# A change to a kernel

A Trainium2 kernel in raw Bass. Each change is traced through the code before it is run; then its result is given, and at the end why.

## The inputs

The reference program's inputs, by name, type and shape:

~~~text
L0_attn_x: float32 [8, 256, 128]
L0_attn_gamma: float32 [1, 1, 128]
L0_attn_beta: float32 [1, 1, 128]
L0_attn_w_qkv: float32 [128, 384]
L0_attn_w_out: float32 [128, 128]
L0_attn_b_out: float32 [128]
L0_ffn_Wr: float32 [8, 128]
L0_ffn_br: float32 [8]
L0_ffn_W1: float32 [8, 512, 128]
L0_ffn_b1: float32 [8, 512]
L0_ffn_W2: float32 [8, 128, 512]
L0_ffn_b2: float32 [8, 128]
L0_ffn_ln_w: float32 [128]
L0_ffn_ln_b: float32 [128]
L0_c: float32 [8, 128]
L0_wmod: float32 [128, 768]
L1_attn_weight_qkv: float32 [128, 384]
L1_attn_out_w: float32 [128, 128]
L1_attn_out_b: float32 [128]
L1_ffn_rW: float32 [128, 8]
L1_ffn_rb: float32 [8]
L1_ffn_W1: float32 [8, 128, 512]
L1_ffn_b1: float32 [8, 512]
L1_ffn_W2: float32 [8, 512, 128]
L1_ffn_b2: float32 [8, 128]
L1_ffn_sW1: float32 [2, 128, 512]
L1_ffn_sb1: float32 [2, 512]
L1_ffn_sW2: float32 [2, 512, 128]
L1_ffn_sb2: float32 [2, 128]
L1_c: float32 [8, 128]
L1_wmod: float32 [128, 768]
~~~

## The kernel

This version passes the check below. Parts that the changes do not touch are left out, as marked.

~~~python
from contextlib import ExitStack
import concourse.bass as bass
from concourse import mybir
F32 = mybir.dt.float32
F16 = mybir.dt.float16
I32 = mybir.dt.int32
U32 = mybir.dt.uint32
ALU = mybir.AluOpType
ACT = mybir.ActivationFunctionType
AX_X = mybir.AxisListType.X
PE = mybir.EngineType.PE
SCALAR = mybir.EngineType.Activation
P = 128
D = 128
B = 8
N = 256
GB = 2
G = B // GB
T = GB * N
TT = T // P
# ... lines 21 to 41 left out
ROWS0 = ("ca1", "sa", "ga", "gab", "cb1", "sb", "gblw", "gblb")
ROWS1 = ("ga", "gab", "cb1", "sb", "gb")
NR0, NR1 = len(ROWS0), len(ROWS1)
PLAN = (
    (-4, 0, "b2_high, x_stats 0 0, late_rows, x_stats 0 1, x_rstd 0 0, gate_rows, late_sa, x_rstd 0 1, "
            "late_mods, split_hi 0, split_hi 1, split_hi 2, rows_store0, modulate_tok 0 0, modulate_tok 0 1, "
            "h_stats 0 0, h_stats 0 1, h_rstd 0 0, late_ca, h_rstd 0 1, normalise 0 0, normalise 0 1, "
            "turn_hn 0 0, gate_rows1, turned_hn 0 0, turn_hn 0 1, keys 0 0, turned_hn 0 1, values 0 0, "
            "keys 0 1, rows_store1, values 0 1, key_max 0 0, base 0 0, exp_keys 0 0, copy_v 0 0, "
            "turn_keys 0 0, copy_e 0 0, key_sums 0 0, key_max 0 1, context 0 0, base 0 1, exp_keys 0 1, "
# ... lines 52 to 63 left out
            "x_gblb 0 1, x_rstd 0 2, x_stats 0 3, split_hi 13, gather 0 0 1, modulate_tok 0 2"),
    (-2, 0, "x_rstd 0 3, gather 0 0 2, h_stats 0 2, gather 0 0 3, modulate_tok 0 3, h_rstd 0 2, gather 0 0 4, "
            "normalise 0 2"),
    (-2, 3, "h_stats 0 3"),
    (0, 1, "gather 0 0 5, turn_hn 0 2, h_rstd 0 3, split_lo 11"),
    (1, 0, "turned_hn 0 2"),
    (1, 1, "split_lo 12, next_weights 11, gather 0 0 6, normalise 0 3, next_weights 12, gather 0 0 7, "
            "split_lo 13, turn_hn 0 3, next_weights 13, keys 0 2, gather 0 0 8, turned_hn 0 3, values 0 2, "
            "key_max 0 2, split_hi 14, gather 0 0 9, base 0 2, keys 0 3, exp_keys 0 2, values 0 3, "
# ... lines 73 to 75 left out
    (2, 1, "gather 0 0 11, base 0 3"),
# ... lines 77 to 130 left out
    (30, 2, "add_ffn 0 1, x_rstd 1 0"),
# ... lines 132 to 135 left out
    (33, 2, "x_rstd 1 1, cast_h 1 0"),
    (34, 1, "base 1 0, scatter 0 1 4, bands0 1 0, normalise 1 1"),
    (34, 2, "scatter 0 1 5, low0 1 0, turn_hn 1 1"),
    (35, 0, "turned_hn 1 1"),
    (35, 1, "scatter 0 1 6, sum0 1 0, cast_h 1 1, scatter 0 1 7, base 1 1, bands0 1 1, copy_q 1 0"),
# ... lines 141 to 186 left out
    (60, 2, "x_rstd 1 2, add_ffn 0 3"),
# ... lines 188 to 191 left out
    (63, 2, "x_rstd 1 3, turn_hn 1 2, gather 1 0 7, normalise 1 3, turned_hn 1 2, turn_hn 1 3, gather 1 0 8, "
            "cast_h 1 2, turned_hn 1 3, base 1 2, bands0 1 2, gather 1 0 9, low0 1 2, cast_h 1 3"),
    (63, 3, "base 1 3"),
# ... lines 195 to 292 left out
def build(nc, dram, out):
    with ExitStack() as ctx:
# ... lines 295 to 299 left out
        def sem(name):
            if name not in sems:
                sems[name] = ctx.enter_context(nc.semaphore(name))
            return sems[name]
# ... lines 304 to 315 left out
        X = sb("X", [P, B * N // P, D])
# ... lines 317 to 319 left out
        rows = sb("rows", [P, 2, 2 * GB, NR0, D])
# ... lines 321 to 349 left out
        hn = [sb(f"hn{p}", [P, TT, D]) for p in range(2)]
# ... lines 351 to 411 left out
        h_tok = [flat(bufc[p], 2 * T, [TT, D]) for p in range(2)]
        ctxm = [flat(bufc[p], 3 * T, [GB, D]) for p in range(2)]
        ctxw = [flat(bufc[p], 3 * T + GB * D, [GB, D]) for p in range(2)]
        qctx = [flat(bufq[p], 0, [GB, D]) for p in range(2)]
# ... lines 416 to 432 left out
        outwb = [hn[p][:, 0:GB, :] for p in range(2)]
# ... lines 434 to 441 left out
        def tiles(g):
            return slice(g * TT, (g + 1) * TT)
# ... lines 444 to 449 left out
        def rowg(l, g, name):
            r = rows[:, g // 2, (g % 2) * GB:(g % 2 + 1) * GB, kind(l, name), :]
            return r.unsqueeze(2).broadcast_to([P, GB, TT // GB, D])
        def rowb(l, g, name):
            return rows[:, g // 2, (g % 2) * GB:(g % 2 + 1) * GB, kind(l, name), :]
        def by_batch(a):
            return a.rearrange("p (b t) d -> p b t d", b=GB)
# ... lines 457 to 464 left out
        def nth(l, g):
            return l * G + g + 1
# ... lines 467 to 505 left out
        def rows_sem(l, g):
            return sem(f"rows_in{l}{g // 2}")
        def whole_program(steps):
# ... lines 509 to 517 left out
            do("setup")
# ... lines 519 to 543 left out
        def _(sp):
# ... lines 545 to 555 left out
            def setup():
                at = 2 * B + 2 * D
                sp.dma_start(modin[:, 0:at], dram["modin"][:, 0:at]).then_inc(sem("modin_in0"), 16)
                sp.dma_start(X[:, 0:HT, :], dram["x"][:, 0:HT, :]).then_inc(sem("x_in0"), 16)
# ... lines 560 to 569 left out
                sp.dma_start(X[:, HT:2 * HT, :], dram["x"][:, HT:2 * HT, :]).then_inc(sem("x_in1"), 16)
# ... lines 571 to 579 left out
                             ).then_inc(sem("rows_out0"), 16)
                sp.wait_ge(sem("rows_out0"), 16)
# ... lines 582 to 616 left out
            def out_store(l, g):
                if l:
                    sp.wait_ge(sem("x_out"), g + 1)
                    sp.dma_start(out[:, tiles(g), :], X[:, tiles(g), :]).then_inc(sem("out_done"), 16)
            def finish():
                sp.wait_ge(sem("out_done"), 16 * G)
            whole_program({"setup": setup, "rows_store0": rows_store0, "rows_store1": rows_store1, "next_weights": next_weights, "x_rows": x_rows, "next_rows": next_rows, "y_load": y_load,
                           "out_store": out_store, "finish": finish})
        @block.tensor
        def _(pe):
# ... lines 627 to 643 left out
            def setup():
# ... lines 645 to 660 left out
            def turn_hn(l, g):
                pe.wait_ge(sem("hn"), nth(l, g))
                transposes(bank[g % 2][0], lambda t: hn[g % 2][:, t, :], sem("hn_turned"))
# ... lines 664 to 690 left out
                mm(bank[g % 2][0][:, 0:GB * D], wqT, ctxw[g % 2].rearrange("p b d -> p (b d)")).then_inc(sem("qctx_ready"), 1)
# ... lines 692 to 694 left out
                    pe.wait_ge(sem("qctx"), nth(l, g))
# ... lines 696 to 703 left out
            def turn_h(l, g):
                pe.wait_ge(sem("h2_tok"), nth(l, g))
                transposes(bank[g % 2][0], lambda t: hn[g % 2][:, t, :], sem("h_turned"))
# ... lines 707 to 874 left out
            whole_program({
                "setup": setup, "late_rows": late_rows, "late_mods": late_mods, "turn_hn": turn_hn, "keys": keys, "values": values, "turn_keys": turn_keys,
# ... lines 877 to 883 left out
        def _(act):
# ... lines 885 to 890 left out
            def setup():
# ... lines 892 to 1001 left out
            whole_program({
                "setup": setup, "b2_high": b2_high, "late_sa": late_sa, "split_hi": split_hi, "turned_hn": turned_hn, "exp_keys": exp_keys, "copy_v": copy_v,
# ... lines 1004 to 1007 left out
        def _(dve):
            V = nc.vector
            chain = [0]
            def link(ins):
                chain[0] += 1
                ins.then_inc(sem("vector_chain"), 1)
                dve.wait_ge(sem("vector_chain"), chain[0])
# ... lines 1015 to 1021 left out
            def rows_from(h):
                dve.wait_ge(sem("sa_ready"), h + 1)
                src = row_bank(4 * h + 2)[:, :].rearrange("p (b k d) -> p b k d", b=2, k=2)
                V.tensor_scalar(rows[:, h, 2:4, 0, :], src[:, :, 1, :], 1.0, None, ALU.add)
                V.tensor_copy(rows[:, h, 2:4, 1, :], src[:, :, 0, :]).then_inc(sem("ca_made"), 1)
            def gates(l):
# ... lines 1028 to 1033 left out
                for n, g in enumerate((modr[:, 2, :], modr[:, 5, :])):
                    V.tensor_scalar(signr[:, 2 * l + n, :], g, 0.0, 2.0, ALU.is_ge, ALU.mult)
                    last = V.tensor_scalar(magr[:, 2 * l + n, :], g, -1.0, None, ALU.mult)
# ... lines 1037 to 1041 left out
                link(V.scalar_tensor_tensor(out=signr[:, both, :], in0=signr[:, both, :], scalar=1.0, in1=magr[:, both, :],
                                            op0=ALU.subtract, op1=ALU.mult))
                if l == 0:
                    dve.wait_ge(sem("bvec_in"), 16)
                    V.tensor_copy(rowc[:, 2, :], signr[:, 0, :])
                    V.tensor_tensor(rowc[:, 3, :], signr[:, 0, :], bvec[:, 0, :], ALU.mult)
                    V.tensor_scalar(rowc[:, 4, :], modr[:, 4, :], 1.0, None, ALU.add)
                    V.tensor_copy(rowc[:, 5, :], modr[:, 3, :])
                    V.tensor_tensor(rowc[:, 6, :], signr[:, 1, :], bvec[:, 1, :], ALU.mult)
                    V.tensor_tensor(rowc[:, 7, :], signr[:, 1, :], bvec[:, 2, :], ALU.mult).then_inc(sem("rows_made0"), 1)
                else:
                    V.tensor_copy(rowc1[:, 0, :], signr[:, 2, :])
                    V.tensor_tensor(rowc1[:, 1, :], signr[:, 2, :], bvec[:, 3, :], ALU.mult)
                    V.tensor_scalar(rowc1[:, 2, :], modr[:, 4, :], 1.0, None, ALU.add)
                    V.tensor_copy(rowc1[:, 3, :], modr[:, 3, :])
                    V.tensor_copy(rowc1[:, 4, :], signr[:, 3, :]).then_inc(sem("rows_made1"), 1)
            def setup():
                dve.wait_ge(sem("exp_c"), 1)
                link(V.tensor_scalar(sig[:, :], sig[:, :], 1.0, None, ALU.add))
                link(V.reciprocal(sig[:, :], sig[:, :]))
                V.tensor_tensor(silu[:, :], sig[:, :], modin[:, 0:2 * B], ALU.mult).then_inc(sem("silu"), 1)
# ... lines 1063 to 1070 left out
            def gate_rows1():
                dve.wait_ge(sem("mod_cols"), 1)
                gates(1)
                dve.wait_ge(sem("vecs_in"), 16)
                col_ps = pY[:, 3 * D:4 * D]
                gate, sign = sig[:, 0:B], sig[:, B:2 * B]
                V.tensor_scalar(cols[:, 1, :], col_ps[:, B:2 * B], 1.0, None, ALU.add)
                V.tensor_copy(cols[:, 0, :], col_ps[:, 0:B])
                V.tensor_scalar(sign, col_ps[:, 2 * B:3 * B], 0.0, 2.0, ALU.is_ge, ALU.mult)
                link(V.tensor_scalar(gate, col_ps[:, 2 * B:3 * B], -1.0, None, ALU.mult))
                link(V.scalar_tensor_tensor(out=gate, in0=col_ps[:, 2 * B:3 * B], scalar=0.25, in1=gate, op0=ALU.max, op1=ALU.max))
                link(V.scalar_tensor_tensor(out=gate, in0=sign, scalar=1.0, in1=gate, op0=ALU.subtract, op1=ALU.mult))
                V.tensor_scalar(cols[:, 2, :], gate, 1.0 / NSH, None, ALU.mult)
                link(V.tensor_tensor(sb2[:, 1:2], vecs[:, 2:3], vecs[:, 3:4], ALU.add))
                link(V.tensor_scalar(sb2[:, 0:1], sb2[:, 1:2], 1.0 / NSH, None, ALU.mult))
                V.tensor_scalar(cols[:, 3, :], gate, sb2[:, 0:1], None, ALU.mult).then_inc(sem("cols_made"), 1)
            def split_lo(n):
                dve.wait_ge(sem("w1_hi"), n + 1)
                V.scalar_tensor_tensor(out=w1[:, n, 1, :], in0=stage[:, n % STG, :], scalar=WSCALE, in1=w1[:, n, 0, :],
                                       op0=ALU.mult, op1=ALU.subtract).then_inc(sem("w1_lo"), 1)
            def x_stats(l, g):
                if l or g >= 2:
                    dve.wait_ge(sem("logits"), nth(l, g) - 2)
                if l:
                    dve.wait_ge(sem("x_ffn"), g + 1)
                else:
                    dve.wait_ge(sem(f"x_in{g // 2}"), 16)
                stats(lambda t: X[:, g * TT + t, :], g % 2, "x_mv")
            def modulate(l, g, o, scale, shift, done):
                p = g % 2
                for t in range(TT):
                    last = V.scalar_tensor_tensor(out=o[:, t:t + 1, :], in0=X[:, g * TT + t:g * TT + t + 1, :],
                                                  scalar=mv[p][:, t, 0:1], in1=row(l, g, scale, t),
                                                  op0=ALU.subtract, op1=ALU.mult)
                link(last)
                for t in range(TT):
                    last = V.scalar_tensor_tensor(out=o[:, t:t + 1, :], in0=o[:, t:t + 1, :], scalar=rstd[p][:, t:t + 1],
                                                  in1=row(l, g, shift, t), op0=ALU.mult, op1=ALU.add)
                last.then_inc(sem(done), 1)
            def modulate_tok(l, g):
                dve.wait_ge(sem("x_rstd"), nth(l, g))
                dve.wait_ge(sem("sa_made"), g // 2 + 1)
                dve.wait_ge(sem("ca_made"), g // 2 + 1)
                modulate(l, g, h_tok[g % 2], "ca1", "sa", "h_tok")
            def h_stats(l, g):
                dve.wait_ge(sem("h_tok"), nth(l, g))
                stats(lambda t: h_tok[g % 2][:, t, :], g % 2, "h_mv")
            def normalise(l, g):
                p = g % 2
                if l:
                    dve.wait_ge(sem("x_rstd"), nth(l, g))
                else:
                    dve.wait_ge(sem("h_rstd"), nth(l, g))
                for t in range(TT):
                    src = X[:, g * TT + t, :] if l else h_tok[p][:, t, :]
                    last = V.tensor_scalar(hn[p][:, t, :], src, mv[p][:, t, 0:1], rstd[p][:, t:t + 1], ALU.subtract, ALU.mult)
                last.then_inc(sem("hn"), 1)
            def key_max(l, g):
                p = g % 2
                dve.wait_ge(sem("k_ready"), nth(l, g))
                V.tensor_reduce(negmax[p][:, 0:GB], bank[p][1][:, :].rearrange("p (b n) -> p b n", b=GB), AX_X, ALU.max,
                                negate=True).then_inc(sem("negmax"), 1)
            def key_sums(l, g):
                p = g % 2
                dve.wait_ge(sem("exp_done"), nth(l, g))
                link(V.reciprocal(rsum[p][:, 0:GB], esum[p][:, 0:GB]))
                V.tensor_scalar(rsum_s[p][:, 0:GB], rsum[p][:, 0:GB], float(DH) ** -0.5, None,
                                ALU.mult).then_inc(sem("rsum_s"), 1)
            def mask_context(l, g):
                p = g % 2
                dve.wait_ge(sem("ctx_ready"), nth(l, g))
                dve.wait_ge(sem("consts"), 1)
                V.tensor_tensor(ctxm[p], bank[p][0][:, 0:GB * D].rearrange("p (b d) -> p b d", d=D),
                                heads[:, :].unsqueeze(1).broadcast_to([P, GB, D]), ALU.mult).then_inc(sem("ctxm"), 1)
            def scale_context(l, g):
                p = g % 2
                dve.wait_ge(sem("ctxw_ready"), nth(l, g))
                dve.wait_ge(sem("rsum_s"), nth(l, g))
                for b in range(GB):
                    last = V.tensor_scalar(ctxw[p][:, b, :], tc(bank[p][1], b), rsum_s[p][:, b:b + 1], None, ALU.mult)
                last.then_inc(sem("ctxw"), 1)
            def copy_qctx(l, g):
                p = g % 2
                dve.wait_ge(sem("qctx_ready"), nth(l, g))
                V.tensor_tensor(qctx[p], bank[p][0][:, 0:GB * D].rearrange("p (b d) -> p b d", d=D), rowb(l, g, "ga"),
                                ALU.mult).then_inc(sem("qctx"), 1)
            def add_att(l, g):
                p = g % 2
                dve.wait_ge(sem("proj_ready"), nth(l, g))
                dve.wait_ge(sem("x_base"), nth(l, g))
                if l == 0:
                    V.tensor_tensor(X[:, tiles(g), :], bank[p][1][:, :].rearrange("p (t d) -> p t d", d=D), X[:, tiles(g), :],
                                    ALU.add).then_inc(sem("x_att"), 1)
                else:
                    dve.wait_ge(sem("rsum"), g + 1)
                    for t in range(TT):
                        last = V.scalar_tensor_tensor(out=X[:, g * TT + t, :], in0=tc(bank[p][1], t), scalar=rsum[p][:, t:t + 1],
# ... lines 1168 to 1173 stand in the diff
                if l == 0:
                    dve.wait_ge(sem("hn"), nth(l, g))
                    V.tensor_tensor(by_batch(h_tok[p]), by_batch(h_tok[p]), rowg(l, g, "ga"), ALU.mult)
                    link(V.tensor_tensor(x, x, rowg(l, g, "gab"), ALU.add))
                    V.tensor_tensor(x, x, by_batch(h_tok[p]), ALU.add).then_inc(sem("x_base"), 1)
                else:
                    V.tensor_tensor(x, x, rowg(l, g, "gab"), ALU.add).then_inc(sem("x_base"), 1)
            def x_gblb(l, g):
                if l == 0:
                    x = by_batch(X[:, tiles(g), :])
                    dve.wait_ge(sem("h2_tok"), nth(l, g))
                    V.tensor_tensor(x, x, rowg(l, g, "gblb"), ALU.add).then_inc(sem("x_gblb"), 1)
            def gate_w(l, g):
                dve.wait_ge(sem("hn_turned"), nth(l, g))
                dve.wait_ge(sem("outw_in"), 16)
                V.tensor_tensor(outwb[g % 2], outwT[:, :].unsqueeze(1).broadcast_to([P, GB, D]), rowb(l, g, "ga"),
                                ALU.mult).then_inc(sem("outwb"), 1)
            def cast_h(l, g):
                dve.wait_ge(sem("hnT"), nth(l, g))
                V.tensor_copy(h16[g % 2], hnT[g % 2][:, :]).then_inc(sem("h16"), 1)
            def copy_q(l, g):
                dve.wait_ge(sem("sum_ready0"), g + 1)
                V.tensor_scalar(qT[g % 2], bank[g % 2][0][:, :], float(D) ** -0.5, None, ALU.mult).then_inc(sem("q_done"), 1)
            def copy_k(l, g):
                dve.wait_ge(sem("sum_ready1"), g + 1)
                V.tensor_copy(kT[g % 2], bank[g % 2][0][:, :]).then_inc(sem("k_done"), 1)
            def score_max(l, g):
                p = g % 2
                dve.wait_ge(sem("scores"), g + 1)
                for b in range(GB):
                    last = V.tensor_reduce(negmax[p][:, 2 * b:2 * b + 2], bank[p][b][:, :].rearrange("p (j n) -> p j n", j=2),
                                           AX_X, ALU.max, negate=True)
                last.then_inc(sem("negmax"), 1)
            def score_sums(l, g):
                dve.wait_ge(sem("exp_done"), nth(l, g))
                V.reciprocal(rsum[g % 2][:, :], esum[g % 2][:, :]).then_inc(sem("rsum"), 1)
            def copy_prob_v(l, g):
                p = g % 2
                dve.wait_ge(sem("prob_turned"), g + 1)
                V.tensor_copy(probT[p][:, 1, :, :].rearrange("p k n -> p (k n)"), bank[p][1][:, :]).then_inc(sem("probT_v"), 1)
            def x2_stats(l, g):
                dve.wait_ge(sem("x_att"), nth(l, g))
                stats(lambda t: X[:, g * TT + t, :], g % 2, "x2_mv")
            def modulate2(l, g):
                p = g % 2
                dve.wait_ge(sem("x2_rstd"), nth(l, g))
                dve.wait_ge(rows_sem(l, g), 16)
                modulate(l, g, hn[p], "cb1", "sb", "h2_tok")
            def split_h(l, g):
                p = g % 2
                dve.wait_ge(sem("h2_tok"), nth(l, g))
                if l:
                    dve.wait_ge(sem(f"x_rows0{g // 2}"), 32)
                else:
                    dve.wait_ge(sem(f"rows_out{g // 2}"), 16)
                hi, lo = (hsplit[:, g // 2, in_half(g), k * D:(k + 1) * D] for k in range(2))
                link(V.tensor_copy(hi, hn[p][:, :, :]))
                V.tensor_tensor(lo, hn[p][:, :, :], hi, ALU.subtract).then_inc(sem("h2_split"), 1)
            def split_xt(l, g):
                if l:
                    p = g % 2
                    dve.wait_ge(sem("hT"), nth(l, g))
                    V.tensor_tensor(xT[p][:, 1, :], hT[p], xT[p][:, 0, :], ALU.subtract).then_inc(sem("xT"), 1)
            def route_top(l, h):
                dve.wait_ge(sem("logits"), nth(l, 2 * h + 1))
                dve.wait_ge(sem("br_in"), 16)
                dve.wait_ge(sem("route_consts"), 1)
                for p in range(2):
                    last = V.tensor_tensor(lg[:, p * TT:(p + 1) * TT, :],
                                           bank[p][1][:, 0:TT * NE].rearrange("p (t e) -> p t e", e=NE),
                                           br[:, l * NE:(l + 1) * NE].unsqueeze(1).broadcast_to([P, TT, NE]), ALU.add)
                link(last)
                for t in range(HT):
                    last = V.max(top[:, t, :], lg[:, t, :])
                link(last)
                V.tensor_tensor(gap[:, :], top[:, :, 0], top[:, :, 1], ALU.subtract).then_inc(sem("gap"), 1)
                for t in range(HT):
                    last = V.max_index(topi[:, t, :], top[:, t, :], lg[:, t, :])
                link(last)
                link(V.tensor_copy(topf[:, :, :], topi[:, :, 0:2]))
# ... lines 1254 to 1257 left out
                V.tensor_tensor(sel[:, :, :], hot[:, 0, :, :], hot[:, 1, :, :], ALU.add).then_inc(sem("route"), 1)
            def route_weights(l, h):
# ... lines 1260 to 1265 left out
                V.tensor_scalar(p0, th[:, :], 0.5, 0.5, ALU.mult, ALU.add)
                V.tensor_scalar(drop, th[:, :], -1.0, None, ALU.mult).then_inc(sem("pw"), 1)
            def place(l, h):
# ... lines 1269 to 1272 left out
                V.tensor_tensor(ranked[:, :, :].rearrange("p (k t) e -> p k (t e)", k=2), hots,
                                o[:, 64:64 + HT * NE].unsqueeze(1).broadcast_to([P, 2, HT * NE]), ALU.mult)
                link(V.tensor_scalar(nb_raw[:, :], o[:, 128:128 + NE], float(P - 1), None, ALU.add))
                V.tensor_reduce(rank_f[:, :], ranked[:, :, :], AX_X, ALU.add)
                link(V.tensor_scalar(nb[:, :], nb_raw[:, :], 7, None, ALU.arith_shift_right))
                V.tensor_copy(rank_i[:, :], rank_f[:, :])
                link(V.tensor_tensor_scan(out=ends[:, :], data0=ones8[:, :], data1=nb[:, :], initial=0.0,
                                          op0=ALU.mult, op1=ALU.add))
# ... lines 1281 to 1287 left out
                link(V.tensor_tensor(started[:, :, :].rearrange("p (k t) e -> p k (t e)", k=2).rearrange(
                                         "p k (t e) -> p (k t) e", e=NE),
                                     hot[:, :, :, :].rearrange("p k t e -> p (k t) e"),
                                     starts[:, :].unsqueeze(1).broadcast_to([P, n, NE]), ALU.mult))
                V.tensor_reduce(eidf[:, :], past[:, :, :], AX_X, ALU.add)
                link(V.tensor_reduce(first_b[:, :], started[:, :, :], AX_X, ALU.add))
                V.tensor_scalar(eid[:, h, 0:NB], eidf[:, :], float(NE - 1), None, ALU.min).then_inc(sem("eid"), 1)
                link(V.tensor_tensor(block_f[:, :], first_b[:, :], block_i[:, :], ALU.add))
                link(V.tensor_tensor(in_col[:, :, :], iotab[:, :].unsqueeze(1).broadcast_to([P, n, NB]),
                                     block_f[:, :].unsqueeze(2).broadcast_to([P, n, NB]), ALU.is_equal))
                V.tensor_tensor(in_col[:, :, :], in_col[:, :, :],
                                tokens[:, :, :].rearrange("p k t -> p (k t)").unsqueeze(2).broadcast_to([P, n, NB]),
                                ALU.mult).then_inc(sem("placed"), 1)
            def indices(l, h):
                o = bank[1][1][:, 192:192 + NB]
                dve.wait_ge(sem("inverted"), nth_half(l, h))
                V.tensor_scalar(x_raw[:, :], o, float(HT * P - 1), None, ALU.add)
                V.tensor_scalar(second[:, h, :], o, float(HT * P), None, ALU.is_gt)
                link(V.scalar_tensor_tensor(out=eidf[:, :], in0=o, scalar=0.0, in1=spare[:, :], op0=ALU.is_equal, op1=ALU.mult))
                V.tensor_tensor(y_at[:, h, :], eidf[:, :], o, ALU.add)
                V.tensor_scalar(x_at[:, h, :], x_raw[:, :], HT * P - 1, None, ALU.bitwise_and).then_inc(sem("x_at"), 1)
            def turned_x(l, h, i):
# ... lines 1310 to 1320 left out
                link(V.tensor_tensor(w, drop, second[:, h, i:i + n], ALU.mult))
                V.tensor_tensor(w, w, p0, ALU.add).then_inc(sem("wt"), 1)
                V.tensor_copy(xsT[:, ck % 2, 0:size], pT16[:, 0:size]).then_inc(sem("xsT"), 1)
            def keep_y(u, l, h, i):
# ... lines 1325 to 1330 left out
                for b in range(n):
                    last = V.tensor_scalar(ysb[:, ck % 2 * CH + b, :], tc(pY, b), wt[:, ck % 3, b:b + 1], None, ALU.mult)
                last.then_inc(sem("y_kept"), 1)
            def combine(l, g):
# ... lines 1335 to 1337 left out
                link(V.tensor_tensor(y0, y0, y1, ALU.add))
                if l == 0:
                    for k in range(2):
                        last = V.tensor_tensor(y0, y0, hsplit[:, h, in_half(g), k * D:(k + 1) * D], ALU.add)
                        if k == 0:
                            link(last)
                else:
                    last = V.tensor_tensor(by_batch(y0), by_batch(y0), rowg(l, g, "gb"), ALU.mult)
                last.then_inc(sem("z"), 1)
            def z_stats(l, g):
                if l == 0:
                    dve.wait_ge(sem("z"), nth(l, g))
                    stats(lambda t: yg[:, g % 2, 0, t, :], g % 2, "z_mv")
            def add_ffn(l, g):
                p = g % 2
                z = yg[:, p, 0, :, :]
                if l == 0:
                    dve.wait_ge(sem("z_rstd"), nth(l, g))
                    dve.wait_ge(sem("x_gblb"), nth(l, g))
                    for t in range(TT):
                        last = V.scalar_tensor_tensor(out=z[:, t:t + 1, :], in0=z[:, t:t + 1, :], scalar=mv[p][:, t, 0:1],
                                                      in1=row(l, g, "gblw", t), op0=ALU.subtract, op1=ALU.mult)
                    link(last)
                    for t in range(TT):
                        last = V.scalar_tensor_tensor(out=X[:, g * TT + t, :], in0=z[:, t, :], scalar=rstd[p][:, t:t + 1],
                                                      in1=X[:, g * TT + t, :], op0=ALU.mult, op1=ALU.add)
                    last.then_inc(sem("x_ffn"), 1)
                else:
                    dve.wait_ge(sem("z"), nth(l, g))
                    dve.wait_ge(sem("shared_done"), g + 1)
                    V.tensor_tensor(X[:, tiles(g), :], X[:, tiles(g), :], z, ALU.add).then_inc(sem("x_out"), 1)
            def shared_add(g):
                dve.wait_ge(sem("s_turned"), g + 1)
                dve.wait_ge(sem("x2_rstd"), nth(1, g))
                V.tensor_tensor(X[:, tiles(g), :], acc_t(g)[:, :].rearrange("p (t d) -> p t d", d=D), X[:, tiles(g), :],
                                ALU.add).then_inc(sem("shared_done"), 1)
            whole_program({
                "setup": setup, "gate_rows": gate_rows, "late_ca": late_ca, "gate_rows1": gate_rows1, "split_lo": split_lo, "x_stats": x_stats,
                "modulate_tok": modulate_tok, "h_stats": h_stats, "base": base, "gate_w": gate_w,
                "normalise": normalise, "key_max": key_max, "key_sums": key_sums, "mask_context": mask_context,
                "scale_context": scale_context, "copy_qctx": copy_qctx, "add_att": add_att, "cast_h": cast_h,
                "copy_q": copy_q, "copy_k": copy_k, "score_max": score_max, "score_sums": score_sums,
                "copy_prob_v": copy_prob_v, "x2_stats": x2_stats, "modulate2": modulate2, "split_h": split_h,
                "split_xt": split_xt, "route_top": route_top, "route_weights": route_weights, "place": place,
                "indices": indices, "turned_x": turned_x, "keep_y": keep_y, "combine": combine, "z_stats": z_stats,
                "add_ffn": add_ffn, "x_gblb": x_gblb, "shared_add": shared_add})
        @block.gpsimd
        def _(pool):
            O = nc.gpsimd
            chain = [0]
            def link(ins):
                chain[0] += 1
                ins.then_inc(sem("pool_chain"), 1)
                pool.wait_ge(sem("pool_chain"), chain[0])
            def rstd_of(name, which=0):
                def step(l, g):
                    if name != "z" or l == 0:
                        p = g % 2
                        pool.wait_ge(sem(name + "_mv"), nth(l, g))
                        link(O.tensor_tensor(veps[p][:, :], mv[p][:, :, 1], eps[:, which, :], ALU.add))
                        O.tensor_tensor(rstd[p][:, :], veps[p][:, :], neghalf[:, :], ALU.pow).then_inc(sem(name + "_rstd"), 1)
                return step
            def setup():
                O.memset(eps[:, 0, :], LN_EPS)
                O.memset(eps[:, 1, :], LN_EPS_FFN)
                O.memset(neghalf[:, :], -0.5)
                O.memset(ones8[:, :], 1.0)
                O.memset(b2r[:, :], 0.0)
                O.memset(wmid[:, :], 0.0)
                O.memset(wband[:, :, :], 0.0)
                link(O.memset(ident[:, :], 0.0))
                link(O.affine_select(out=ident[:, :], in_=ident[:, :], compare_op=ALU.not_equal, fill=1.0, base=0,
                                     pattern=[[-1, P]], channel_multiplier=1))
                link(O.memset(heads[:, :], 0.0))
                for h in range(D // DH):
                    s = slice(h * DH, (h + 1) * DH)
                    link(O.memset(heads[s, s], 1.0))
                O.tensor_copy(ident16[:, :], ident[:, :]).then_inc(sem("consts"), 1)
                pool.wait_ge(sem("consts"), 1)
                O.tensor_tensor(pick[:, :, :], ident[:, 0:2 * NE].unsqueeze(2).broadcast_to([P, 2 * NE, P]),
                                ident[:, BAND:BAND + 2 * NE].unsqueeze(2).broadcast_to([P, 2 * NE, P]), ALU.add
                                ).then_inc(sem("pick_made"), 1)
                O.iota(iota8[:, :], [[1, NE]], base=0, channel_multiplier=0, allow_small_or_imprecise_dtypes=True)
                O.iota(iotab[:, :], [[1, NB]], base=0, channel_multiplier=0, allow_small_or_imprecise_dtypes=True)
                O.iota(iotar[:, :], [[1, P]], base=0, channel_multiplier=0, allow_small_or_imprecise_dtypes=True)
                O.iota(spare[:, :], [[P, NB]], base=1 + 2 * HT * P, channel_multiplier=1, allow_small_or_imprecise_dtypes=True)
                O.iota(tokens[:, :, :], [[HT * P, 2], [1, HT]], base=1, channel_multiplier=HT, allow_small_or_imprecise_dtypes=True)
# ... lines 1425 to 1430 stand in the diff
                    pool.wait_ge(sem("x_at"), nth_half(l, h))
                    pool.wait_ge(sem(f"x_rows{l}{h}"), 32)
                if starts_chunk(i) and ck >= 2:
                    pool.wait_ge(sem("xsT"), ck - 1)
                if l:
                    pool.wait_ge(sem("up"), unit_of(l, h, i) - AHEAD)
                O.indirect_dma_start(out=xrow[:, ck % 2 * CH + PLACE[i], :], out_offset=None, in_=xtok[l][h],
                                     in_offset=bass.IndirectOffsetOnAxis(ap=x_at[:, h, i:i + 1], axis=0)
                                     ).then_inc(sem(f"xs_in{ck % 2}"), 16)
            def scatter(l, h, i):
                ck = chunk_no(l, h, i)
                if starts_chunk(i):
                    pool.wait_ge(sem("y_kept"), ck + 1)
                O.indirect_dma_start(out=ytok[l][h], out_offset=bass.IndirectOffsetOnAxis(ap=y_at[:, h, i:i + 1], axis=0),
# ... lines 1445 to 1451 stand in the diff
    import numpy as np
    import concourse.bacc as bacc
    from concourse.bass_utils import run_bass_kernel_spmd
    v = {k: np.asarray(a) for k, a in inputs.items()}
    l0 = {k[3:]: a for k, a in v.items() if k.startswith("L0_")}
    l1 = {k[3:]: a for k, a in v.items() if k.startswith("L1_")}
    def by_chunk(b):
        return b.reshape(-1, FC, P).transpose(2, 0, 1).reshape(P, -1)
    def down(w):
        return w.reshape(-1, FC, P, D).transpose(0, 2, 1, 3).reshape(-1, P, F)
    w_qkv = l0["attn_w_qkv"]
    arrays = {
        "x": l0["attn_x"].reshape(-1, P, D).transpose(1, 0, 2),
        "modin": np.concatenate([l0["c"].T, l1["c"].T, l0["wmod"], l1["wmod"]], axis=1),
        "bvec": np.stack([l0["attn_b_out"], l0["ffn_ln_w"], l0["ffn_ln_b"], l1["attn_out_b"]]),
        "br": np.concatenate([l0["ffn_br"], l1["ffn_rb"]]),
        "vecs": np.concatenate([l0["attn_gamma"].reshape(D, 1), l0["attn_beta"].reshape(D, 1), l1["ffn_sb2"].T,
                                by_chunk(l0["ffn_b1"]), by_chunk(l1["ffn_b1"]), by_chunk(l1["ffn_sb1"])], axis=1),
        "att0": np.concatenate([w_qkv[:, D:2 * D], w_qkv[:, 2 * D:], l0["attn_w_out"], w_qkv[:, :D].T,
                                l0["ffn_Wr"].T, l1["ffn_rW"]], axis=1),
        "att1": np.concatenate([l1["attn_weight_qkv"], l1["attn_out_w"].T], axis=1),
        "b2": np.concatenate([l0["ffn_b2"], l1["ffn_b2"]]),
        "w1": np.concatenate([l0["ffn_W1"].transpose(0, 2, 1), l1["ffn_W1"], l1["ffn_sW1"]]),
        "w2": np.concatenate([down(l0["ffn_W2"].transpose(0, 2, 1)), down(l1["ffn_W2"]), down(l1["ffn_sW2"])]),
    }
    arrays = {f"in_{n}": np.ascontiguousarray(arrays[n]) for n in INPUTS}
    nc = bacc.Bacc("TRN2", target_bir_lowering=False, num_devices=1)
    dram = {n: nc.dram_tensor(f"in_{n}", arrays[f"in_{n}"].shape, F32, kind="ExternalInput").ap() for n in INPUTS}
    out = nc.dram_tensor("out", (P, B * N // P, D), F32, kind="ExternalOutput").ap()
    build(nc, dram, out)
    r = run_bass_kernel_spmd(nc, [arrays], core_ids=[0])
    return r.results[0]["out"].transpose(1, 0, 2).reshape(B, N, D)
~~~

## The check

Each version is built for the chip and then run in the instruction-level simulator with its race detector on. The run must end, and the outputs must be finite and agree with the reference within bounds. A version can fail by a data race, a semaphore race, a deadlock, NaN or inf, wrong values, a read of memory that it has not written, or a refusal by the build. The simulator fills memory that was never written with NaN and refuses most reads of bytes that still belong to an earlier tile.

## Change 1, to the kernel above

~~~diff
--- before.py
+++ after.py
@@ -1168,6 +1168,8 @@
                                                       in1=X[:, g * TT + t, :], op0=ALU.mult, op1=ALU.add)
                     last.then_inc(sem("x_att"), 1)
             def base(l, g):
+                if l == 0 and g < 2:
+                    return
                 p = g % 2
                 x = by_batch(X[:, tiles(g), :])
                 dve.wait_ge(rows_sem(l, g), 16)
@@ -1425,6 +1427,16 @@
                 link(O.memset(ones1[:, :], 1.0))
                 O.affine_select(out=below[:, :], in_=ones16, compare_op=ALU.is_gt, fill=0.0, base=0,
                                 pattern=[[1, P]], channel_multiplier=-1).then_inc(sem("route_consts"), 1)
+            def base(l, g):
+                if l == 0 and g < 2:
+                    x = by_batch(X[:, tiles(g), :])
+                    h = by_batch(h_tok[g])
+                    pool.wait_ge(rows_sem(l, g), 16)
+                    pool.wait_ge(sem("h_tok"), nth(l, g))
+                    link(O.tensor_tensor(x, x, rowg(l, g, "gab"), ALU.add))
+                    pool.wait_ge(sem("hn"), nth(l, g))
+                    link(O.tensor_tensor(h, h, rowg(l, g, "ga"), ALU.mult))
+                    O.tensor_tensor(x, x, h, ALU.add).then_inc(sem("x_base"), 1)
             def gather(l, h, i):
                 ck = chunk_no(l, h, i)
                 if i == 0:
@@ -1445,7 +1457,7 @@
                                      in_=ysb[:, ck % 2 * CH + PLACE[i], :], in_offset=None
                                      ).then_inc(sem(f"y_out{ck % 2}"), 16)
             whole_program({
-                "setup": setup, "x_rstd": rstd_of("x"), "h_rstd": rstd_of("h"),
+                "setup": setup, "base": base, "x_rstd": rstd_of("x"), "h_rstd": rstd_of("h"),
                 "x2_rstd": rstd_of("x2"), "z_rstd": rstd_of("z", 1), "gather": gather, "scatter": scatter})
 INPUTS = ("modin", "x", "bvec", "br", "vecs", "att0", "att1", "b2", "w1", "w2")
 def kernel(**inputs):
~~~

### Trace

1. Hunks in order.
 - Vector `base(l, g)` gains `if l == 0 and g < 2: return`. Gone for (0,0) and (0,1): the wait on `rows_sem(l, g)`, the wait on `hn`, three operations on `h_tok[p]` and `X[:, tiles(g), :]`, one `vector_chain` link, and the `x_base` increment.
 - GpSimd gains `base(l, g)`: waits on `rows_in00` and `h_tok`, adds `gab` into X, waits on `hn`, multiplies `h_tok[g]` by `ga`, adds into X, increments `x_base`. It uses two `pool_chain` links.
 - The GpSimd step table gains `"base": base`.

2. Legality of the new operands. X and `rows` come from `sb`, so they are SBUF. `h_tok[g]` is a view of `bufc[g]`, whose allocation line is left out. `by_batch` gives [128, 2, 2, 128] and `rowg` gives [128, 2, 2, 128] with one zero step, which is three free dimensions. These are the operands the Vector version had, and elementwise `tensor_tensor` on GpSimd works on SBUF. `kind(0, "ga")` and `kind(0, "gab")` name entries of `ROWS0`. No PSUM operand appears, so nothing is refused on that ground.

3. Inside the new GpSimd step. `x += gab` is linked, `h *= ga` is linked, and then `x += h` reads both. Each link waits for its own instruction through `chain[0]`. The Trainium skill's page on the GPSIMD engine warns that consecutive Pool instructions are not a barrier between cores; both dependencies here carry a semaphore wait, so both are covered.

4. Does the early `x += gab` overtake a reader of X? `x_stats(0, g)` and the first loop of `modulate` read those tiles. The second loop ends in `last.then_inc(sem(done), 1)` with `done` = `h_tok`, after `link(last)` of the first. GpSimd waits `h_tok` >= 1 for g=0 and >= 2 for g=1. That wait closes the hazard on X.

5. Does `h *= ga` overtake a reader of `h_tok`? `h_stats` and `normalise` read it on Vector; `normalise` increments `hn` on its last instruction. GpSimd waits `hn` >= 1, then >= 2. Closed for both values of g.

6. The next writer of `h_tok[0]` is `modulate_tok 0 2`. Before it, `add_att(0, 0)` on Vector executed `dve.wait_ge(sem("x_base"), nth(l, g))`, with value 1. The printed plan has `x_gblb 0 1` ahead of `modulate_tok 0 2`; it waits for `h2_tok` 2, which comes after `x_att` 2, so both GpSimd increments are seen by then. `h_tok[1]` follows in the same way.

7. Is `x_base` now met by increments from two engines? GpSimd raises it to 1, then 2; Vector `base 0 2` raises it to 3. `base 0 2` comes after `modulate_tok 0 2` in the plan, thus after Vector observed 2 in `add_att 0 1`. The value 3 cannot be mixed with the earlier ones. No semaphore race shows.

8. Deadlock? At `base 0 0` GpSimd has issued `x_rstd 0 0`, `x_rstd 0 1`, `h_rstd 0 0` and `h_rstd 0 1`. Its waits need `modulate_tok 0 0`, `normalise 0 0` and the SP row load after `rows_store0`, all earlier in the plan. `base 0 1` needs `normalise 0 1`, also earlier. `whole_program` is partly left out, but step names such as `setup` are already shared by engines. No cycle appears.

9. Waits that left with the removed block. Vector lost `dve.wait_ge(rows_sem(l, g), 16)` for g=0 and g=1. Which other Vector reads of `rows` relied on it? `modulate_tok` reads `ca1` and `sa`, guarded by `sa_made` and `ca_made`. `modulate2` has its own `dve.wait_ge(rows_sem(l, g), 16)`. `copy_qctx` differs: it runs `dve.wait_ge(sem("qctx_ready"), nth(l, g))` and then `V.tensor_tensor(qctx[p], ..., rowb(l, g, "ga"), ALU.mult)`. It reads `rows[:, 0, 0:2, kind(0,"ga"), :]` with no row wait of its own.

10. Does another path order that read for (0,0)? The bytes are the ones `rows_in00` announces. Candidates in order:
 - `qctx_ready` comes from a TensorE product of `wqT` and `ctxw`. `ctxw` comes from `scale_context`, which waits `ctxw_ready` and `rsum_s`. `ctxm` comes from `mask_context`, which waits `ctx_ready` and `consts`. The context comes from keys, values and exponentials built on `hn`. None of the printed waits is on `rows_in00`.
 - `hn` comes from `h_tok`, which uses only `ca1` and `sa`.
 - `x_base` would carry the row wait over from GpSimd, but its Vector reader is `add_att`, which also waits `proj_ready`, and the projection follows `qctx` (`pe.wait_ge(sem("qctx"), nth(l, g))`). That is after the read.
 - After `base 0 0` and `base 0 1` the next GpSimd step is `x2_rstd`, which needs `x_att`; the increments behind it, such as that of `x_rstd 0 2`, come later still. Those seen earlier, up to `h_rstd 0 1`, precede the GpSimd row wait.
 - The SP wait on `rows_out0` covers the store to DRAM, not the load back. The Trainium skill's DMA page says only the full completion count means data has landed, so issue order on SP gives nothing.

11. Before the change, `base 0 0` on Vector preceded `copy_qctx 0 0` with the row wait, and the in-order Vector queue held the later read behind it. Now Vector can reach `copy_qctx 0 0` with the load of `ga` still unordered. The same holds for (0,1). From (0,2) on, Vector `base` still waits. Part of the plan and the SP load lines are left out, as are some TensorE and ScalarE bodies, so an unseen wait in that chain cannot be excluded; none is printed.

12. Would this show first as values? The chain to `qctx` is long, so the load may well land in time and the numbers may be right. The detector judges ordering, though, so a Vector read of `rows` that runs with the load issued but not waited for is reported, however soon the load lands.

13. Weighing. The moved arithmetic, the `h_tok` and X hazards, the shared `x_base` and the progress of the queues all close. What stays open is the `ga` read in `copy_qctx(0, 0)`, whose only cover was the removed Vector wait on `rows_in00`. The forecast is a data race between the row-load DMA and that Vector read; NaN or wrong values would need a late load and rank below it.

Verdict before the run: it fails with a data race (chance of passing: 9 in 100).

### Result

The version failed with a data race.

~~~text
RaceCondition: Single-core race (core 0)
READ(rows) without proper synchronization with prior op WRITE(rows) that updates rows_in00 to 16, but this READ only waited on rows_in00 >= 0. The prior op is SDMA packets on HWDGE queue of SP (qSPDynamicHW) engines 0,1,2,3,4,5,6,7,8,9,10,11,12,13,14,15 (#26 on engine 0).
Prior Instruction I-81 :  SP DMACopy wait:S[rows_out0]>=16 out=[dt.float32@rows_set+256:[[8192, 128], [1024, 4], [1, 768]]] in=[dt.float32@rows_dram_set+256:[[0, 128], [1664, 4], [1, 768]]] queue=qSPDynamicHW mode=Copy oob_is_err=True cce_op=AluOpType.bypass single_packet=False ant_dge_precooked=True  update:S[rows_in00]+=16
Current Instruction I-14230 : DVE TensorTensor wait:S[qctx_ready]>=1 out=[dt.float32@bufq0_set:[[1024, 128], [1, 256]]] in=[dt.float32@pA00_set:[[512, 128], [1, 256]], dt.float32@rows_set+256:[[8192, 128], [1024, 2], [1, 128]]] op=AluOpType.mult  update:S[qctx]++1
~~~

## Trying a fix

Steps 9 to 11 found it. DVE instruction I-14230, waiting on `qctx_ready` and raising `qctx`, is `copy_qctx(0, 0)`; its `rows` operand at +256 is `ga`, kind 2 times 128. I-81 writes it, raising `rows_in00` to 16, while Vector waited only for 0.

~~~diff
--- before.py
+++ after.py
@@ -1153,4 +1153,5 @@
                 p = g % 2
                 dve.wait_ge(sem("qctx_ready"), nth(l, g))
+                dve.wait_ge(rows_sem(l, g), 16)
                 V.tensor_tensor(qctx[p], bank[p][0][:, 0:GB * D].rearrange("p (b d) -> p b d", d=D), rowb(l, g, "ga"),
                                 ALU.mult).then_inc(sem("qctx"), 1)
~~~

The new wait puts the full count of `rows_in00` before the `ga` read in `copy_qctx`, for both early groups. `modulate2` already waits so, and `x_gblb` and `add_ffn` read `rows` after it on Vector. The load follows `rows_store0` early in the plan and needs nothing from `copy_qctx`, so no deadlock is expected. What remains is a left-out reader, or a writer into `bufc`, that leaned on the old Vector order; the printed lines show none. Chance of passing: 87 in 100.

The patched version passed the check.

The run confirms that one row wait before the `ga` read removes the race with GpSimd's `base` kept; the patched version was not run on a chip. It cures the fault and gives up no printed part of the change. For groups 2 and 3 the wait repeats Vector's `base`. The forecast's "needs nothing from `copy_qctx`" rested on left-out SP lines; the run ended, so no deadlock arose. Its "the printed lines show none" passed over `gate_w`, a printed Vector reader of `ga` with no row wait of its own; where it runs is in left-out plan lines.

## Why change 1 failed

The deciding rule is in the Trainium skill's DMA page: only the full count of 16 means that all the data has landed. In the passing kernel, `dve.wait_ge(rows_sem(l, g), 16)` in Vector's `base(0, 0)` stood earlier in the same queue and covered the later read. The printed lines give a chip no other order, so a late load would give a wrong `ga`. Neither version was run on a chip, so how often the load would be late is not known.

The trace in hindsight. The forecast was right. Steps 9 and 10 decided it: they found that `copy_qctx` has no row wait and followed its producers back without meeting `rows_in00`. The message settles the doubt in step 11 about an unseen wait, for group 0.

One claim goes further than the code shows. Step 11 says "The same holds for (0,1)". If `add_att 0 0` runs before `copy_qctx 0 1` on Vector, its wait for `x_base` >= 1 brings in GpSimd's wait on the same `rows_in00`. That part of the plan is left out, and the message names only group 0. Step 9 also leaves `gate_w` out of its list: it reads `ga` through `rowb` on Vector with no row wait of its own. The printed plan does not show where it runs; the patched version passed with `gate_w` as it was, so no fault showed there.

Steps 2 and 8 rested partly on left-out lines (`bufc`, `whole_program`). The patched version passed with the same GpSimd `base`, which supports the closings in steps 2 to 8 in the simulator. No second fault was named.

To carry over. When a step that holds a DMA wait moves to another engine, list every later read or write of the loaded buffer on the old engine. Check that each one still follows a wait for the full count: its own, an earlier one in the same queue, or another engine's wait that reaches it through a semaphore chain before the access.
